# A change to a kernel

A Trainium2 kernel in raw Bass. Each change is traced through the code before it is run; then its result is given, and at the end why.

## The inputs

From the reference program:

~~~python
kernel_name = 'mk_conv_preact_d4_conv_nchw64_r2_b1ac08'
~~~

The reference program's inputs, by name, type and shape:

~~~text
x: float32 [32, 32, 56, 56]
L0_conv_W: float32 [56, 56]
L1_conv_spatial_weight: float32 [25]
L2_conv_w: float32 [1, 1, 3]
L3_conv_temperature: float32 [4, 1, 1]
L3_conv_w_qkv: float32 [160, 32]
L3_conv_w_dw3: float32 [160, 1, 3, 3]
L3_conv_w_dw5: float32 [160, 1, 5, 5]
L3_conv_w_dw7: float32 [160, 1, 7, 7]
L3_conv_w_fuse: float32 [160, 480]
L3_conv_b_fuse: float32 [160]
L3_conv_w_proj: float32 [32, 32]
~~~

## The kernel

This version passes the check below. Parts that the changes do not touch are left out, as marked.

~~~python
from contextlib import ExitStack
import numpy as np
import concourse.bass as bass
from concourse import mybir
B, C, H, W = 32, 32, 56, 56
N = H * W
P = 128
TB = P // C
T = B // TB
CS = C // 2
UB = P // CS
U = B // UB
# ... lines 13 to 15 left out
WP = W + 2 * R3
# ... lines 17 to 19 left out
NF = 4
SEG = N // NF
# ... lines 22 to 27 stand in the diff
        k = p
        while k >= 1:
            pieces, full = [], n // (2 * p)
            rem, base = n - full * 2 * p, full * 2 * p
# ... lines 32 to 50 left out
def size(piece):
    return piece[1] * piece[4] * piece[6]
def pair_views(buf, piece, unit):
    base, nb, sb, j0, ng, sg, w, d = piece
    u = unit
    if sg == 0:
        if sb == 0:
            lo = (base + j0) * u
            return buf[:, lo:lo + w * u], buf[:, lo + d * u:lo + (d + w) * u]
        r = buf[:, base * u:(base + nb * sb) * u].rearrange("p (b r) -> p b r", r=sb * u)
        return r[:, :, j0 * u:(j0 + w) * u], r[:, :, (j0 + d) * u:(j0 + d + w) * u]
    if sb == 0:
        r = buf[:, (base + j0) * u:(base + j0 + ng * sg) * u].rearrange(
            "p (g two k) -> p g two k", two=2, k=w * u)
        return r[:, :, 0, :], r[:, :, 1, :]
    r = buf[:, base * u:(base + nb * sb) * u].rearrange("p (b r) -> p b r", r=sb * u)
    r = r[:, :, j0 * u:(j0 + ng * sg) * u].rearrange("p b (g two k) -> p b g two k", two=2, k=w * u)
    return r[:, :, :, 0, :], r[:, :, :, 1, :]
def packed_view(buf, at, piece, unit):
    _, nb, sb, _, ng, sg, w, _ = piece
    r = buf[:, at * unit:(at + size(piece)) * unit]
    if sg == 0:
        return r if sb == 0 else r.rearrange("p (b k) -> p b k", b=nb)
    if sb == 0:
        return r.rearrange("p (g k) -> p g k", g=ng)
    return r.rearrange("p (b g k) -> p b g k", b=nb, g=ng)
def placed(stages):
    out, at = [], 0
    for pieces in stages:
        rows, here = [], 0
        for piece in pieces:
# ... lines 82 to 86 left out
ROW_NET, ROW_PAIRS = placed(network(N))
IMG_NET, IMG_PAIRS = placed(network(H))
TMP = max(max(n for _, _, n in ROW_NET), W * max(n for _, _, n in IMG_NET))
# ... lines 90 to 92 left out
def program(nc, x, wdct_t, keep, ident_in, same_batch, same_head, shifts, sw, gate_w, temp,
# ... lines 94 to 97 left out
    with ctx:
# ... lines 99 to 117 left out
        x3_u = x3d.rearrange("(u b c) n -> u b c n", b=UB, c=C)
        out_u = out.rearrange("(u b c) n -> u b c n", b=UB, c=C)
        out_tb = out.rearrange("(t b c) n -> t b c n", b=TB, c=C)
# ... lines 121 to 131 stand in the diff
        bias = sb("bias", [P, 2])
        tempc = sb("tempc", [P, 1])
        small = sb("small", [P, 64])
        stats = sb("stats", [P, 7, 6])
        psum = ctx.enter_context(nc.psum_tensor("psum", [P, 8, 512], f32))
# ... lines 137 to 143 stand in the diff
            if name not in sems:
                sems[name] = ctx.enter_context(nc.semaphore(name))
            return sems[name]
        round_done = sem("round_done")
        go = {n: sem("go_" + n) for n in ("pe", "act", "dve", "pool")}
        def end_round(eng, name):
            eng.drain().then_inc(round_done, 1)
            eng.wait_ge(go[name], 1)
            eng.sem_clear(go[name])
        def close_round(sp, used):
            sp.wait_ge(round_done, len(go))
            for s in used:
                sp.sem_clear(s)
            sp.sem_clear(round_done)
            for n in go:
                sp.sem_inc(go[n], 1)
        def newton(link, root, square, spare):
            link(nc.vector.tensor_tensor(spare, root, root, ALU.mult))
            link(nc.vector.scalar_tensor_tensor(out=spare, in0=spare, scalar=-0.5, in1=square,
                                                op0=ALU.mult, op1=ALU.mult))
            link(nc.vector.scalar_tensor_tensor(out=root, in0=spare, scalar=1.5, in1=root,
                                                op0=ALU.add, op1=ALU.mult))
        s_const, s_rows, s_imgw, s_img, s_ydct = (sem(n) for n in (
            "s_const", "s_rows", "s_imgw", "s_img", "s_ydct"))
        s_chain, s_sq_in, s_sq_out = sem("s_chain"), sem("s_sq_in"), sem("s_sq_out")
        s_dct1, s_dct1c, s_dct2, s_dct2c = (sem(n) for n in ("s_dct1", "s_dct1c", "s_dct2", "s_dct2c"))
        s_taps, s_wmm, s_wcp = sem("s_taps"), sem("s_wmm"), sem("s_wcp")
        s_zero, s_norm = sem("s_zero"), sem("s_norm")
        setup_sems = [s_const, s_rows, s_imgw, s_img, s_ydct, s_chain, s_sq_in, s_sq_out,
# ... lines 173 to 178 stand in the diff
        gwc = take(st, 3)
        shf = take(st, 3 * P).rearrange("p (j m) -> p j m", j=3)
        wdct = take(st, H)
# ... lines 182 to 191 left out
        wqz = [take(st, 4 * P).rearrange("p (j m) -> p j m", j=4) for _ in range(2)]
# ... lines 193 to 205 stand in the diff
                for a, b, d in ((0, 9, dw3), (9, 34, dw5), (34, 83, dw7)):
                    sp.dma_start(dws[g][0:cn, a:b], d[c0:c0 + cn, :]).then_inc(s_const, 16)
            sp.wait_ge(s_zero, 1)
            for g, (c0, cn) in enumerate(parts):
                for j in range(4):
                    sp.dma_start(wqz[g][0:cn, j, C * j:C * j + C], wqkv[c0:c0 + cn, :]).then_inc(s_const, 16)
            for b in range(TB):
                sp.dma_start(projm[C * b:C * b + C, C * b:C * b + C], proj_t).then_inc(s_const, 16)
            for c in range(2):
                sp.dma_start(rows2[B * c:B * c + B, :], x.rearrange("(b c) n -> b c n", c=C)[:, c, :]).then_inc(s_rows, 16)
# ... lines 216 to 225 left out
        def setup_vector(dve):
            done = [0]
            def link(ins):
                done[0] += 1
                ins.then_inc(s_chain, 1)
                dve.wait_ge(s_chain, done[0])
# ... lines 232 to 290 left out
        def setup_tensor(pe):
# ... lines 292 to 309 left out
            for g in range(NG):
# ... lines 311 to 313 left out
                for j in range(4):
                    dx = 4 * (g % 2) + j
                    if dx < 7:
                        for q, (_, cn) in enumerate(parts):
                            mm.append((wqz[q][0:cn, j, :], fs[q][0:cn, (g // 2) * 7 + dx, :]))
# ... lines 319 to 348 stand in the diff
        A_INIT = sem("a_init")
        def rect(v, r0, rows, dh, dw):
            return v[:, r0 + dh:r0 + dh + rows, R1 + dw:R1 + dw + W]
        def img3(v):
            return v.rearrange("p (h w) -> p h w", w=W)
        def a_sync(sp, t):
            sp.dma_start(xt, x_t[t]).then_inc(a_x, 16)
            for b in range(TB):
                sp.dma_start(yt[C * b:C * b + 2, :], ydct_t[t, b]).then_inc(a_y, 16)
            sp.wait_ge(a_x3, 1)
            sp.dma_start(x3_t[t], xt).then_inc(a_st, 16)
            sp.wait_ge(a_xp, 1)
            sp.dma_start(xpad_t[t], xp).then_inc(a_st, 16)
            sp.wait_ge(a_st, 32)
        def a_pool(pool):
            for g in range(24):
# ... lines 365 to 371 stand in the diff
                                        ALU.mult).then_inc(a_q, 1)
        def a_vector(dve):
            done, norms = [0], [0]
            def link(ins):
                done[0] += 1
                ins.then_inc(a_ch, 1)
                dve.wait_ge(a_ch, done[0])
            def group_norm(dst):
# ... lines 380 to 387 left out
                newton(link, small[:, 4:5], small[:, 2:3], small[:, 5:6])
                return nc.vector.tensor_scalar(dst, img3(xt), small[:, 0:1], small[:, 4:5], ALU.subtract, ALU.mult)
            dve.wait_ge(a_x, 16)
# ... lines 391 to 416 stand in the diff
                if g >= 2:
                    dve.wait_ge(a_dot, g - 1)
                nc.vector.tensor_tensor(img3(prd[g % 2]), rect(xn, r0, EH, 0, 0), rect(xn, r0, EH, dh, dw),
                                        ALU.mult).then_inc(a_pr, 1)
            products(0)
            for g in range(24):
# ... lines 423 to 431 left out
                for i in range(4):
                    rows = min(8, EH - 8 * i)
# ... lines 434 to 458 left out
            dve.wait_ge(a_e, 1)
            link(nc.vector.tensor_scalar_add(small[:, 14:15], small[:, 13:14], 1.0))
            link(nc.vector.reciprocal(small[:, 15:16], small[:, 14:15]))
            nc.vector.scalar_tensor_tensor(out=img3(xt), in0=xi, scalar=small[:, 15:16], in1=img3(xt),
                                           op0=ALU.mult, op1=ALU.add).then_inc(a_x3, 1)
            dve.wait_ge(a_x3, 1)
            group_norm(xpi).then_inc(a_xp, 1)
        def a_scalar(act):
            act.wait_ge(a_sqi, 1)
# ... lines 468 to 476 stand in the diff
                if i == 2:
                    act.wait_ge(a_yc, 1)
# ... lines 479 to 497 stand in the diff
                if g + 1 < 24:
                    dots(g + 1)
                if g == 12:
                    pe.wait_ge(a_half, 1)
# ... lines 502 to 512 left out
                last.then_inc(a_acc, 1)
            pe.wait_ge(a_yv, 1)
            nc.tensor.matmul(psum[:, 7, 0:1], convm[:, :], small[:, 12:13], start=True, stop=True).then_inc(a_yc, 1)
        def a_init(dve):
# ... lines 517 to 520 left out
            nc.vector.memset(xp, 0.0)
# ... lines 522 to 539 stand in the diff
            for d in range(2):
                for s, (at, _, n) in enumerate(IMG_NET):
                    q = d * SI + s
# ... lines 543 to 592 stand in the diff
        st = [NWD * (N + TMP)]
        cx = [take(st, WP * WP) for _ in range(2)]
        co = [[take(st, N), take(st, N)] for _ in range(2)]
        WORD_AT = [1, 2, 3, 4]
        CROWS = 8
# ... lines 598 to 624 stand in the diff
                    for m, (o0, on) in enumerate(parts):
                        if n >= 2:
                            pe.wait_ge(c_ev, n - 1)
                        for g in range(NG):
                            y0, x0 = CROWS * r + g // 2, 4 * (g % 2)
                            last = nc.tensor.matmul(psum[0:on, n % 2, 0:CROWS * W], wt[:, g, o0:o0 + on],
# ... lines 631 to 639 stand in the diff
                        if b >= 2 and r == 0 and m == 0:
                            act.wait_ge(c_st[b % 2], 80)
                        nc.scalar.activation(co[b % 2][m][0:on, 448 * r:448 * r + 448], psum[0:on, n % 2, 0:448],
                                             ACT.Identity, bias=bias[0:on, m:m + 1]).then_inc(c_ev, 1)
# ... lines 644 to 659 stand in the diff
            for s, (at, _, n) in enumerate(ROW_NET):
# ... lines 661 to 730 stand in the diff
        eam = [take(st, NF * P) for _ in range(2)]
# ... lines 732 to 738 stand in the diff
            def load(k, a):
                for i in range(2):
                    sp.dma_start(eqk[i], words_t[1 + 2 * a + i, ts[k]]).then_inc(es[k]["qk"], 16)
            load(0, 0)
            sp.dma_start(ev, words_t[0, ts[0]]).then_inc(es[0]["v"], 16)
            for k, t in enumerate(ts):
                e = es[k]
                for _ in range(18):
                    yield
                sp.wait_ge(e["tr"], 2 * NM)
                load(k, 1)
                for _ in range(E_SLOTS - 4 - 18):
                    yield
                sp.wait_ge(e["oc"], 16)
                sp.dma_start(prod_t[t], eo1).then_inc(e["st"], 16)
                if k + 1 < len(ts):
                    load(k + 1, 0)
                    sp.dma_start(ev, words_t[0, ts[k + 1]]).then_inc(es[k + 1]["v"], 16)
                for _ in range(4):
                    yield
            for k in range(len(ts)):
                sp.wait_ge(es[k]["st"], 16)
        def e_scalar(act, tiles):
            for k in range(tiles):
# ... lines 763 to 765 left out
                for a in range(2):
# ... lines 767 to 780 left out
                    for i in range(2):
                        for f in range(NF):
                            v = segment(eqk[i], a == 0, f)
                            ins = nc.scalar.activation(v, v, ACT.Copy, scale=rn_c[:, NF * i + f:NF * i + f + 1])
                        ins.then_inc(e["sc"], 1)
                        yield
                    for i in range(2 * NM):
# ... lines 788 to 792 left out
                        nc.scalar.activation(eqt[i // NM][0:TC, at:at + 4, :],
                                             psum[0:TC, n % 2, 0:512].rearrange("p (a m) -> p a m", m=P),
                                             ACT.Copy).then_inc(e["trc"], 1)
                        if i % 2:
                            yield
                    for f in range(NF):
                        n = NF * a + f
                        yield
# ... lines 801 to 806 stand in the diff
                                             ACT.Copy).then_inc(e["ptc"], 1)
                        yield
                for n in range(8):
                    act.wait_ge(e["o"], n + 1)
                    at = n // 2 * SEG + n % 2 * 392
                    nc.scalar.activation(eo1[:, at:at + 392], psum[:, 6 + n % 2, 0:392], ACT.Copy).then_inc(e["oc"], 1)
# ... lines 813 to 816 left out
        def e_vector(dve, tiles):
            for k in range(tiles):
                e = es[k]
                done = [0]
                def link(ins):
                    done[0] += 1
                    ins.then_inc(e["ch"], 1)
                    dve.wait_ge(e["ch"], done[0])
                for a in range(2):
# ... lines 826 to 834 left out
                    for f in range(NF):
                        n = NF * a + f
                        w = eam[n % 2]
# ... lines 838 to 847 stand in the diff
                        nc.vector.tensor_scalar_mul(w, w, small[:, 50:51]).then_inc(e["p"], 1)
                        yield
# ... lines 850 to 918 left out
        def back_masks(sp, net, unit, where, q0=0, beside=iter(())):
# ... lines 920 to 944 left out
        def back_vector(dve, net, unit, bufs, tmps, q0=0, beside=iter(())):
            for i, (_, rows, _) in enumerate(reversed(net)):
                q = q0 + i
                for w in range(2):
                    dve.wait_ge(f_cp[w], q + 1)
                    dve.wait_ge(f_mld[w][q % 2], 16 * (q // 2 + 1))
                    for piece, at in rows:
                        lo, hi = pair_views(bufs[w], piece, unit)
# ... lines 953 to 955 left out
                for w in range(2):
                    dve.wait_ge(f_lo[w], q + 1)
                    for piece, at in rows:
                        lo, hi = pair_views(bufs[w], piece, unit)
# ... lines 960 to 964 left out
        st = [0]
# ... lines 966 to 1011 left out
        st = [0]
# ... lines 1013 to 1041 left out
        def g_vector(dve):
# ... lines 1043 to 1045 left out
            for w in range(2):
                dve.wait_ge(f_hi[w], 2 * SI)
                nc.vector.tensor_tensor(gx[w], gx[w], gw[1][w], ALU.add).then_inc(f_add, 1)
# ... lines 1049 to 1051 left out
        def _(sp):
            setup_sync(sp)
            close_round(sp, setup_sems)
            close_round(sp, [A_INIT])
# ... lines 1056 to 1075 stand in the diff
            f_sync(sp, FR - 1, iter(()))
            close_round(sp, f_sems)
            with sp.Fori(0, GR) as r:
                g_sync(sp, r)
                close_round(sp, f_sems)
        @block.gpsimd
        def _(pool):
            end_round(pool, "pool")
            end_round(pool, "pool")
# ... lines 1085 to 1097 stand in the diff
            with pool.Fori(0, GR):
                end_round(pool, "pool")
        @block.scalar
        def _(act):
            setup_scalar(act)
            end_round(act, "act")
            end_round(act, "act")
# ... lines 1105 to 1123 stand in the diff
                end_round(act, "act")
            f_scalar(act, iter(()))
# ... lines 1126 to 1130 left out
        def _(dve):
# ... lines 1132 to 1136 left out
                a_vector(dve)
                end_round(dve, "dve")
# ... lines 1139 to 1152 stand in the diff
                end_round(dve, "dve")
            f_vector(dve, iter(()))
# ... lines 1155 to 1159 left out
        def _(pe):
            setup_tensor(pe)
            end_round(pe, "pe")
            end_round(pe, "pe")
# ... lines 1164 to 1177 stand in the diff
                e_tensor(pe, 2)
                f_tensor(pe)
# ... lines 1180 to 1184 left out
def kernel(**inputs):
# ... lines 1186 to 1188 left out
    rows = np.arange(P)
# ... lines 1190 to 1215 left out
    for name, a in arrays.items():
        a = np.ascontiguousarray(a)
        given[f"in_{name}"] = a
        args.append(nc.dram_tensor(f"in_{name}", a.shape, mybir.dt.from_np(a.dtype), kind="ExternalInput").ap())
    args.append(nc.dram_tensor("out_0", (B * C, N), mybir.dt.float32, kind="ExternalOutput").ap())
# ... lines 1221 to 1223 left out
~~~

## The check

Each version is built for the chip and then run in the instruction-level simulator with its race detector on. The run must end, and the outputs must be finite and agree with the reference within bounds. A version can fail by a data race, a semaphore race, a deadlock, NaN or inf, wrong values, a read of memory that it has not written, or a refusal by the build. The simulator fills memory that was never written with NaN and refuses most reads of bytes that still belong to an earlier tile. The race detector takes semaphore waits and drains, with what follows from them, as order. Queue order serves between TensorE's matmuls and transposes, except in the row-tile case below; on another engine it does not order a compute instruction's write after an earlier compute instruction's read, whatever the distance. It also counts as data races, when nothing orders them, two engines on one PSUM bank and 32-partition quadrant, reads included; two matmuls from different row tiles of one tiling mode into one bank and quadrant; and two Pool instructions in which different Q7 cores both read or both write the same 16 partitions, the cores being counted from each operand's start partition. A wait on an engine's compute instruction covers its earlier compute instructions. Most reads of SBUF or PSUM bytes last written under another tensor's name are refused, padding included.

## Change 1, to the kernel above

~~~diff
--- before.py
+++ after.py
@@ -22,6 +22,7 @@
 TC = 112
 NM = SEG // TC
 EPS_GN = 1e-5
+ARENA = 48400
 def network(n):
     stages, p = [], 1
     while p < n:
@@ -121,11 +122,10 @@
         rd_tb = rd.rearrange("(t b c) n -> t b c n", b=TB, c=C)
         def sb(name, shape, dt=f32):
             return ctx.enter_context(nc.sbuf_tensor(name, shape, dt))
-        arena = sb("arena", [P, 47500])
+        arena = sb("arena", [P, ARENA])
         masks = sb("masks", [P, 4, TMP], u8)
         ident = sb("ident", [P, P])
-        ones4 = sb("ones4", [P, P])
-        head4 = sb("head4", [P, NF, P])
+        head1 = sb("head1", [P, P])
         convm = sb("convm", [P, P])
         wt = sb("wt", [P, NG, O])
         projm = sb("projm", [P, P])
@@ -137,7 +137,7 @@
         def take(state, cols):
             at = state[0]
             state[0] += cols
-            assert state[0] <= 47500, state
+            assert state[0] <= ARENA, state
             return arena[:, at:at + cols]
         sems = {}
         def sem(name):
@@ -173,6 +173,7 @@
                       s_dct1, s_dct1c, s_dct2, s_dct2c, s_taps, s_wmm, s_wcp, s_zero, s_norm]
         st = [0]
         diag = take(st, 25 * P).rearrange("p (k m) -> p k m", k=25)
+        ones4 = take(st, P)
         a_free = st[0]
         swc = take(st, 25)
         keep_f = take(st, 2 * 8 * W)
@@ -193,13 +194,11 @@
         parts = [(0, P), (P, O - P)]
         fs = [f_lo, f_hi]
         def setup_sync(sp):
-            for dst, src in ((ident[:, :], ident_in), (ones4[:, :], same_batch), (wdct[0:H, :], wdct_t),
+            for dst, src in ((ident[:, :], ident_in), (ones4, same_batch), (head1[:, :], same_head), (wdct[0:H, :], wdct_t),
                              (swc, sw), (gwc, gate_w), (shf, shifts.rearrange("j p m -> p j m")),
                              (tempc[:, :], temp), (bias[:, 0:1], bias_in[0:P, :]),
                              (bias[0:O - P, 1:2], bias_in[P:O, :]), (keep_f[0:H].rearrange("p (c i j) -> p c i j", c=2, i=8), keep)):
                 sp.dma_start(dst, src).then_inc(s_const, 16)
-            for f in range(NF):
-                sp.dma_start(head4[:, f, :], same_head).then_inc(s_const, 16)
             for g, (c0, cn) in enumerate(parts):
                 for j in range(3):
                     sp.dma_start(fz[g][0:cn, j, :], fuse_t[j * O + c0:j * O + c0 + cn, :]).then_inc(s_const, 16)
@@ -319,30 +318,37 @@
                 for n, (a, b) in enumerate(mm):
                     last = nc.tensor.matmul(psum[:, g % 4, 0:O], a, b, start=(n == 0), stop=(n == len(mm) - 1))
                 last.then_inc(s_wmm, 1)
-        CONSTS = 10 + NF + 2 * 6 + 8 + TB
+        CONSTS = 11 + 2 * 6 + 8 + TB
         NWD = 5
         a_x, a_y, a_st = sem("a_x"), sem("a_y"), sem("a_st")
         a_ch, a_sqi, a_sqo, a_norm = sem("a_ch"), sem("a_sqi"), sem("a_sqo"), sem("a_norm")
         a_sq, a_n2, a_nrm, a_rn = sem("a_sq"), sem("a_n2"), sem("a_nrm"), sem("a_rn")
+        a_wide, a_rt, a_rni, a_sp = sem("a_wide"), sem("a_rt"), sem("a_rni"), sem("a_sp")
         a_g0, a_q, a_pr, a_dot, a_s, a_g, a_acc, a_half = (sem(n) for n in (
             "a_g0", "a_q", "a_pr", "a_dot", "a_s", "a_g", "a_acc", "a_half"))
         a_yv, a_yc, a_e, a_x3, a_xp = sem("a_yv"), sem("a_yc"), sem("a_e"), sem("a_x3"), sem("a_xp")
         a_sems = [a_x, a_y, a_st, a_ch, a_sqi, a_sqo, a_norm, a_sq, a_n2, a_nrm, a_rn, a_g0, a_q, a_pr, a_dot,
-                  a_s, a_g, a_acc, a_half, a_yv, a_yc, a_e, a_x3, a_xp]
+                  a_s, a_g, a_acc, a_half, a_yv, a_yc, a_e, a_x3, a_xp, a_wide, a_rt, a_rni, a_sp]
         st = [a_free]
         xt = take(st, N)
         yt = take(st, N)
         xn = take(st, HP * HP).rearrange("p (h w) -> p h w", w=HP)
         rn = take(st, HP * HP).rearrange("p (h w) -> p h w", w=HP)
         EH = H // 2 + R1
+        w_at = st[0]
         both = take(st, 2 * EH * W)
         prd = [both[:, 0:EH * W], both[:, EH * W:]]
-        nn = both[:, 0:N]
         qq = [take(st, EH * W) for _ in range(2)]
         ss = [take(st, HP * HP).rearrange("p (h w) -> p h w", w=HP) for _ in range(2)]
+        g_at = st[0]
         gg = [take(st, N // 2) for _ in range(4)]
         xp = take(st, XPN)
         g0 = take(st, N)
+        NB = N // TC
+        n2 = psum[0:TC, 7, 0:NB * TB]
+        nr, nt = (take(st, NB * TB)[0:TC] for _ in range(2))
+        spread = NB * TB * C
+        wide = [arena[0:TC, at:at + spread].rearrange("p (k c) -> p k c", c=C) for at in (w_at, g_at)]
         xi = xn[:, R1:R1 + H, R1:R1 + W]
         rni = rn[:, R1:R1 + H, R1:R1 + W]
         xpi = xp[:, 0:WP * WP].rearrange("p (h w) -> p h w", w=WP)[:, R3:R3 + H, R3:R3 + W]
@@ -365,7 +371,7 @@
                 dh, dw = HALF_TAPS[g % 12]
                 r0 = (H // 2) * (g // 12)
                 if g == 0:
-                    pool.wait_ge(a_rn, 1)
+                    pool.wait_ge(a_rni, 7)
                 if g >= 2:
                     pool.wait_ge(a_s, g - 1)
                 nc.gpsimd.tensor_tensor(img3(qq[g % 2]), rect(rn, r0, EH, 0, 0), rect(rn, r0, EH, dh, dw),
@@ -391,26 +397,19 @@
             dve.wait_ge(a_y, 16 * TB)
             link(nc.vector.tensor_tensor(xt, xt, yt, ALU.add))
             group_norm(xi).then_inc(a_norm, 1)
-            dve.wait_ge(a_nrm, 7)
-            link(nc.vector.tensor_scalar_max(nn, nn, 1e-18))
-            link(nc.vector.reciprocal(nn, nn))
-            link(nc.vector.tensor_tensor(g0, nn, nn, ALU.mult))
+            dve.wait_ge(a_nrm, 1)
+            link(nc.vector.tensor_scalar_max(nr, nr, 1e-18))
+            link(nc.vector.reciprocal(nr, nr))
+            newton(link, nr, n2, nt)
+            link(nc.vector.tensor_tensor(nt, nr, nr, ALU.mult))
+            nc.vector.scalar_tensor_tensor(out=nt, in0=nt, scalar=1e8, in1=n2, op0=ALU.min,
+                                           op1=ALU.mult).then_inc(a_rn, 1)
             for i in range(7):
-                c = slice(448 * i, 448 * i + 448)
-                last = nc.vector.scalar_tensor_tensor(out=g0[:, c], in0=g0[:, c], scalar=-0.5,
-                                                      in1=psum[:, i, 0:448], op0=ALU.mult, op1=ALU.mult)
-            link(last)
-            nc.vector.scalar_tensor_tensor(out=rni, in0=img3(g0), scalar=1.5, in1=img3(nn),
-                                           op0=ALU.add, op1=ALU.mult).then_inc(a_rn, 1)
-            dve.wait_ge(a_rn, 1)
-            link(nc.vector.tensor_tensor(img3(g0), rni, rni, ALU.mult))
-            for i in range(7):
-                c = slice(448 * i, 448 * i + 448)
-                last = nc.vector.scalar_tensor_tensor(out=g0[:, c], in0=g0[:, c], scalar=1e8,
-                                                      in1=psum[:, i, 0:448], op0=ALU.min, op1=ALU.mult)
-            link(last)
-            nc.vector.scalar_tensor_tensor(out=img3(g0), in0=img3(g0), scalar=1.0, in1=xi,
-                                           op0=ALU.add, op1=ALU.mult).then_inc(a_g0, 1)
+                dve.wait_ge(a_sp, i + 1)
+                rows = slice(8 * i, 8 * i + 8)
+                nc.vector.scalar_tensor_tensor(out=img3(g0)[:, rows, :],
+                                               in0=psum[:, i, 0:448].rearrange("p (h w) -> p h w", w=W), scalar=1.0,
+                                               in1=xi[:, rows, :], op0=ALU.add, op1=ALU.mult).then_inc(a_g0, 1)
             def products(g):
                 dh, dw = HALF_TAPS[g % 12]
                 r0 = (H // 2) * (g // 12)
@@ -468,9 +467,15 @@
             nc.scalar.activation(small[:, 3:4], small[:, 2:3], ACT.Sqrt).then_inc(a_sqo, 1)
             act.wait_ge(a_norm, 1)
             nc.scalar.activation(img3(g0), xi, ACT.Square).then_inc(a_sq, 1)
+            act.wait_ge(a_n2, 1)
+            nc.scalar.activation(nr, n2, ACT.Sqrt).then_inc(a_nrm, 1)
+            act.wait_ge(a_rn, 1)
+            for v, out_ in ((nr, wide[0]), (nt, wide[1])):
+                nc.scalar.activation(out_, v.unsqueeze(2).to_broadcast([TC, NB * TB, C]), ACT.Copy).then_inc(a_wide, 1)
             for i in range(7):
-                act.wait_ge(a_n2, i + 1)
-                nc.scalar.activation(nn[:, 448 * i:448 * i + 448], psum[:, i, 0:448], ACT.Sqrt).then_inc(a_nrm, 1)
+                act.wait_ge(a_rt, i + 1)
+                nc.scalar.activation(rni[:, 8 * i:8 * i + 8, :],
+                                     psum[:, i, 0:448].rearrange("p (h w) -> p h w", w=W), ACT.Copy).then_inc(a_rni, 1)
             for i in (2, 3):
                 act.wait_ge(a_sqi, i)
                 nc.scalar.activation(small[:, 3:4], small[:, 2:3], ACT.Sqrt).then_inc(a_sqo, 1)
@@ -479,19 +484,31 @@
                     nc.scalar.activation(small[:, 13:14], psum[:, 7, 0:1], ACT.Exp, scale=-1.0).then_inc(a_e, 1)
         def a_tensor(pe):
             pe.wait_ge(a_sq, 1)
-            for i in range(7):
-                nc.tensor.matmul(psum[:, i, 0:448], ones4[:, :], g0[:, 448 * i:448 * i + 448],
-                                 start=True, stop=True).then_inc(a_n2, 1)
+            for k in range(NB):
+                last = nc.tensor.matmul(n2[:, TB * k:TB * k + TB], g0[:, TC * k:TC * k + TC], ones4[:, 0::C],
+                                        start=True, stop=True)
+            last.then_inc(a_n2, 1)
+            for q, done_ in enumerate((a_rt, a_sp)):
+                pe.wait_ge(a_wide, q + 1)
+                for i in range(7):
+                    if q:
+                        pe.wait_ge(a_rni, i + 1)
+                    for j in range(4):
+                        k = 4 * i + j
+                        last = nc.tensor.transpose(psum[:, i, TC * j:TC * j + TC],
+                                                   wide[q][:, TB * k:TB * k + TB, :].rearrange("p b c -> p (b c)"),
+                                                   ident[0:TC, 0:TC])
+                    last.then_inc(done_, 1)
             def dots(g):
                 pe.wait_ge(a_pr, g + 1)
                 if g:
                     pe.wait_ge(a_s, g)
                 for i in range(4):
                     n = W * min(8, EH - 8 * i)
-                    last = nc.tensor.matmul(psum[:, 4 + i, 0:n], ones4[:, :], prd[g % 2][:, 448 * i:448 * i + n],
+                    last = nc.tensor.matmul(psum[:, 4 + i, 0:n], ones4, prd[g % 2][:, 448 * i:448 * i + n],
                                             start=True, stop=True)
                 last.then_inc(a_dot, 1)
-            pe.wait_ge(a_g0, 1)
+            pe.wait_ge(a_g0, 7)
             dots(0)
             for g in range(24):
                 dh, dw = HALF_TAPS[g % 12]
@@ -522,18 +539,16 @@
             nc.vector.memset(yt, 1e-8).then_inc(A_INIT, 1)
             dve.wait_ge(A_INIT, 1)
         b_in, b_out, b_mst = sem("b_in"), sem("b_out"), [sem(f"b_mst{i}") for i in range(3)]
-        b_cp, b_mk, b_lo, b_hi, b_xp = sem("b_cp"), sem("b_mk"), sem("b_lo"), sem("b_hi"), sem("b_xp")
-        b_turn = sem("b_turn")
-        b_sems = [b_in, b_out, *b_mst, b_cp, b_mk, b_lo, b_hi, b_xp, b_turn]
+        b_cp, b_mk, b_hi, b_xp = sem("b_cp"), sem("b_mk"), sem("b_hi"), sem("b_xp")
+        b_sems = [b_in, b_out, *b_mst, b_cp, b_mk, b_hi, b_xp]
         st = [0]
         bx = take(st, XPN)
         bxi = bx[:, 0:WP * WP].rearrange("p (h w) -> p h w", w=WP)[:, R3:R3 + H, R3:R3 + W]
         bk = [take(st, N), take(st, N)]
-        btmp = take(st, TMP)
         SI = len(IMG_NET)
         def turned(v):
             return v.rearrange("p (h w) -> p w h", w=W)
-        def b_sync(sp, u):
+        def b_sync(sp, u, beside):
             for b in range(UB):
                 sp.dma_start(bx[CS * b:CS * b + CS, :], xpad_u[u, b, 0:CS]).then_inc(b_in, 16)
             count = [0, 0, 0]
@@ -543,50 +558,77 @@
                     sp.wait_ge(b_mk, q + 1)
                     sp.dma_start(img_masks[2 * u + d, :, at * W:(at + n) * W], masks[:, q % 3, 0:n * W]).then_inc(b_mst[q % 3], 16)
                     count[q % 3] += 1
+                    if q % 3 == 2:
+                        next(beside, None)
             sp.wait_ge(b_xp, 1)
             for b in range(UB):
                 sp.dma_start(xpad_u[u, b, 0:CS], bx[CS * b:CS * b + CS, :]).then_inc(b_out, 16)
+            for _ in beside:
+                pass
             for i in range(3):
                 sp.wait_ge(b_mst[i], 16 * count[i])
             sp.wait_ge(b_out, 16 * UB)
-        def b_scalar(act):
+        def unpaired(rows, n):
+            free = set(range(n))
+            for (base, nb, sb_, j0, ng, sg, w, d), _ in rows:
+                for b in range(nb):
+                    for g in range(ng):
+                        for i in range(w):
+                            low = base + b * sb_ + j0 + g * sg + i
+                            free -= {low, low + d}
+            runs = []
+            for i in sorted(free):
+                if runs and runs[-1][1] == i:
+                    runs[-1][1] = i + 1
+                else:
+                    runs.append([i, i + 1])
+            return runs
+        def b_scalar(act, beside):
             act.wait_ge(b_in, 16 * UB)
-            nc.scalar.activation(img3(bk[0]), bxi, ACT.Copy).then_inc(b_turn, 1)
+            nc.scalar.activation(img3(bk[0]), bxi, ACT.Copy).then_inc(b_cp, 1)
             for d in range(2):
                 if d == 1:
                     act.wait_ge(b_hi, SI)
-                    nc.scalar.activation(img3(bk[1]), turned(bk[0]), ACT.Copy).then_inc(b_turn, 1)
-                act.wait_ge(b_turn, d + 1)
+                    act.wait_ge(b_cp, SI + 1)
+                    nc.scalar.activation(img3(bk[0]), turned(bk[SI % 2]), ACT.Copy).then_inc(b_cp, 1)
                 for s, (_, rows, _) in enumerate(IMG_NET):
                     q = d * SI + s
-                    if q:
+                    act.wait_ge(b_cp, q + 1 + d)
+                    if s:
                         act.wait_ge(b_hi, q)
-                    for piece, at in rows:
-                        last = nc.scalar.activation(packed_view(btmp, at, piece, W),
-                                                    pair_views(bk[d], piece, W)[0], ACT.Copy)
-                    last.then_inc(b_cp, 1)
+                    src, dst = bk[s % 2], bk[1 - s % 2]
+                    runs = unpaired(rows, H)
+                    for i, (lo, hi) in enumerate(runs):
+                        ins = nc.scalar.activation(dst[:, W * lo:W * hi], src[:, W * lo:W * hi], ACT.Copy)
+                    if runs:
+                        ins.then_inc(b_cp, 1)
+                    else:
+                        act.sem_inc(b_cp, 1)
+                    if q % 3 == 2:
+                        next(beside, None)
             act.wait_ge(b_hi, 2 * SI)
-            nc.scalar.activation(bxi, turned(bk[1]), ACT.Copy).then_inc(b_xp, 1)
+            act.wait_ge(b_cp, 2 * SI + 2)
+            nc.scalar.activation(bxi, turned(bk[SI % 2]), ACT.Copy).then_inc(b_xp, 1)
+            for _ in beside:
+                pass
         def b_vector(dve):
             for d in range(2):
                 for s, (_, rows, _) in enumerate(IMG_NET):
                     q = d * SI + s
-                    dve.wait_ge(b_cp, q + 1)
+                    src, dst = bk[s % 2], bk[1 - s % 2]
+                    dve.wait_ge(b_cp, q + 1 + d)
+                    if q:
+                        dve.wait_ge(b_hi, q)
                     if q >= 3:
                         dve.wait_ge(b_mst[q % 3], 16 * (q // 3))
                     for piece, at in rows:
-                        last = nc.vector.tensor_tensor(packed_view(masks[:, q % 3, :], at, piece, W),
-                                                       packed_view(btmp, at, piece, W),
-                                                       pair_views(bk[d], piece, W)[1], ALU.is_gt)
+                        lo, hi = pair_views(src, piece, W)
+                        last = nc.vector.tensor_tensor(packed_view(masks[:, q % 3, :], at, piece, W), lo, hi, ALU.is_gt)
                     last.then_inc(b_mk, 1)
-                    for piece, at in rows:
-                        lo, hi = pair_views(bk[d], piece, W)
-                        last = nc.vector.tensor_tensor(lo, packed_view(btmp, at, piece, W), hi, ALU.min)
-                    last.then_inc(b_lo, 1)
-                    dve.wait_ge(b_lo, q + 1)
-                    for piece, at in rows:
-                        lo, hi = pair_views(bk[d], piece, W)
-                        last = nc.vector.tensor_tensor(hi, packed_view(btmp, at, piece, W), hi, ALU.max)
+                    for op, side in ((ALU.min, 0), (ALU.max, 1)):
+                        for piece, at in rows:
+                            lo, hi = pair_views(src, piece, W)
+                            last = nc.vector.tensor_tensor(pair_views(dst, piece, W)[side], lo, hi, op)
                     last.then_inc(b_hi, 1)
         c_in, c_mm, c_ev, c_st = [sem("c_in0"), sem("c_in1")], sem("c_mm"), sem("c_ev"), [sem("c_st0"), sem("c_st1")]
         c_sems = [*c_in, c_mm, c_ev, *c_st]
@@ -598,27 +640,27 @@
         CCH = H // CROWS
         xpad_tb = xpad.rearrange("(t b c) n -> t b c n", b=TB, c=C)
         words_tb = words.rearrange("w (t b c) n -> w t b c n", b=TB, c=C)
-        def c_sync(sp, t):
+        def c_sync(sp, t, bs):
             def load(b):
                 for j in range(4):
                     sp.dma_start(cx[b % 2][C * j:C * j + C, :],
-                                 xpad_tb[t, b, :, j:j + WP * WP]).then_inc(c_in[b % 2], 16)
-            load(0)
-            load(1)
-            for b in range(TB):
+                                 xpad_tb[t, bs[b], :, j:j + WP * WP]).then_inc(c_in[b % 2], 16)
+            for b in range(min(2, len(bs))):
+                load(b)
+            for b in range(len(bs)):
                 for _ in range(2 * CCH + (b == 0)):
                     yield
                 sp.wait_ge(c_ev, 2 * CCH * (b + 1))
-                if b + 2 < TB:
+                if b + 2 < len(bs):
                     load(b + 2)
                 for wi, w in enumerate(WORD_AT):
-                    sp.dma_start(words_tb[w, t, b], co[b % 2][0][C * wi:C * wi + C, :]).then_inc(c_st[b % 2], 16)
-                sp.dma_start(words_tb[0, t, b], co[b % 2][1][0:C, :]).then_inc(c_st[b % 2], 16)
-            for i in range(2):
-                sp.wait_ge(c_st[i], 16 * 5 * 2)
-        def c_tensor(pe):
+                    sp.dma_start(words_tb[w, t, bs[b]], co[b % 2][0][C * wi:C * wi + C, :]).then_inc(c_st[b % 2], 16)
+                sp.dma_start(words_tb[0, t, bs[b]], co[b % 2][1][0:C, :]).then_inc(c_st[b % 2], 16)
+            for i in range(min(2, len(bs))):
+                sp.wait_ge(c_st[i], 16 * 5 * ((len(bs) + 1 - i) // 2))
+        def c_tensor(pe, images):
             n = 0
-            for b in range(TB):
+            for b in range(images):
                 pe.wait_ge(c_in[b % 2], 64 * (b // 2 + 1))
                 xv = cx[b % 2].rearrange("p (h w) -> p h w", w=WP)
                 for r in range(CCH):
@@ -631,9 +673,9 @@
                                                     xv[:, y0:y0 + CROWS, x0:x0 + W], start=(g == 0), stop=(g == NG - 1))
                         last.then_inc(c_mm, 1)
                         n += 1
-        def c_scalar(act):
+        def c_scalar(act, images):
             n = 0
-            for b in range(TB):
+            for b in range(images):
                 for r in range(CCH):
                     for m, (o0, on) in enumerate(parts):
                         act.wait_ge(c_mm, n + 1)
@@ -644,16 +686,60 @@
                         n += 1
                         yield
         d_ld = [sem(f"d_ld{w}") for w in range(NWD)]
-        d_cp = [sem(f"d_cp{w}") for w in range(NWD)]
-        d_hi = [sem(f"d_hi{w}") for w in range(NWD)]
+        d_cp = [sem(f"d_cp{w}") for w in range(3)]
+        d_hi = [sem(f"d_hi{w}") for w in range(3)]
         d_mst = [sem(f"d_mst{i}") for i in range(3)]
         d_mk, d_lo, d_plo, d_st = sem("d_mk"), sem("d_lo"), sem("d_plo"), sem("d_st")
         d_sems = [*d_ld, *d_cp, *d_hi, *d_mst, d_mk, d_lo, d_plo, d_st]
         st = [0]
-        dw_ = [take(st, N) for _ in range(NWD)]
-        dtmp = [take(st, TMP) for _ in range(NWD)]
+        dall = take(st, NWD * N).rearrange("p (w n) -> p w n", w=NWD)
+        dtmps = take(st, NWD * TMP).rearrange("p (w n) -> p w n", w=NWD)
+        dw_ = [dall[:, w, :] for w in range(NWD)]
+        DUOS = ((1, 3), (3, 5))
         SR = len(ROW_NET)
-        def d_sync(sp, t, beside):
+        def together(piece):
+            return piece[2] == 0 or piece[5] == 0 or piece[6] == 1
+        def duo_views(piece, w0, w1):
+            base, nb, sb_, j0, ng, sg, w, d = piece
+            ws = slice(w0, w1)
+            if sg == 0 and sb_ == 0:
+                lo = base + j0
+                return dall[:, ws, lo:lo + w], dall[:, ws, lo + d:lo + d + w]
+            if sb_ == 0:
+                v = dall[:, ws, base + j0:base + j0 + ng * sg].rearrange("p w (g two k) -> p w g two k", two=2, k=w)
+                return v[:, :, :, 0, :], v[:, :, :, 1, :]
+            v = dall[:, ws, base:base + nb * sb_].rearrange("p w (b r) -> p w b r", r=sb_)
+            if sg == 0:
+                return v[:, :, :, j0:j0 + w], v[:, :, :, j0 + d:j0 + d + w]
+            return v[:, :, :, j0:j0 + ng * sg:2], v[:, :, :, j0 + d:j0 + d + ng * sg:2]
+        def duo_packed(at, piece, w0, w1):
+            _, nb, sb_, _, ng, sg, w, _ = piece
+            v = dtmps[:, w0:w1, at:at + size(piece)]
+            if sg == 0:
+                return v if sb_ == 0 else v.rearrange("p w (b k) -> p w b k", b=nb)
+            if sb_ == 0:
+                return v.rearrange("p w (g k) -> p w g k", g=ng)
+            return v.rearrange("p w (b g) -> p w b g", b=nb)
+        def duo_mask(mask, at, piece, w0, w1):
+            _, nb, sb_, _, ng, sg, w, _ = piece
+            v = mask[:, at:at + size(piece)]
+            if sg == 0:
+                v = v if sb_ == 0 else v.rearrange("p (b k) -> p b k", b=nb)
+            elif sb_ == 0:
+                v = v.rearrange("p (g k) -> p g k", g=ng)
+            else:
+                v = v.rearrange("p (b g) -> p b g", b=nb)
+            return v.unsqueeze(1).to_broadcast([P, w1 - w0, *v.shape[1:]])
+        def parts_of(rows, w0, w1):
+            for piece, at in rows:
+                if w1 - w0 > 1 and together(piece):
+                    yield (*duo_views(piece, w0, w1), lambda m, q=piece, a=at: duo_mask(m, a, q, w0, w1),
+                           duo_packed(at, piece, w0, w1))
+                else:
+                    for w in range(w0, w1):
+                        yield (*pair_views(dall[:, w, :], piece, 1), lambda m, q=piece, a=at: packed_view(m, a, q, 1),
+                               packed_view(dtmps[:, w, :], at, piece, 1))
+        def d_sync(sp, t, beside, slots=1):
             for w in range(NWD):
                 sp.dma_start(dw_[w], words_t[w, t]).then_inc(d_ld[w], 16)
             count = [0, 0, 0]
@@ -661,70 +747,71 @@
                 sp.wait_ge(d_mk, s + 1)
                 sp.dma_start(row_masks[t, :, at:at + n], masks[:, s % 3, 0:n]).then_inc(d_mst[s % 3], 16)
                 count[s % 3] += 1
-                if s < 2 or s >= 4:
-                    next(beside, None)
+                if slots > 1 or s < 2 or s >= 4:
+                    for _ in range(slots):
+                        next(beside, None)
             for _ in beside:
                 pass
             for w in range(NWD):
-                sp.wait_ge(d_hi[w], SR)
+                sp.wait_ge(d_hi[(w + 1) // 2], SR)
                 sp.dma_start(words_t[w, t], dw_[w]).then_inc(d_st, 16)
             for i in range(3):
                 sp.wait_ge(d_mst[i], 16 * count[i])
             sp.wait_ge(d_st, 16 * NWD)
-        def d_scalar(act, beside):
+        def d_scalar(act, beside, slots=1):
             for s, (_, rows, _) in enumerate(ROW_NET):
-                for w in range(NWD):
+                for k, (w0, w1) in enumerate(((0, 1), *DUOS)):
                     if s == 0:
-                        act.wait_ge(d_ld[w], 16)
+                        for w in range(w0, w1):
+                            act.wait_ge(d_ld[w], 16)
                     else:
-                        act.wait_ge(d_hi[w], s)
-                    for piece, at in rows:
-                        last = nc.scalar.activation(packed_view(dtmp[w], at, piece, 1),
-                                                    pair_views(dw_[w], piece, 1)[0], ACT.Copy)
-                    last.then_inc(d_cp[w], 1)
-                if s >= 2:
-                    next(beside, None)
+                        act.wait_ge(d_hi[k], s)
+                    for lo, _, _, packed in parts_of(rows, w0, w1):
+                        last = nc.scalar.activation(packed, lo, ACT.Copy)
+                    last.then_inc(d_cp[k], 1)
+                if slots > 1 or s >= 2:
+                    for _ in range(slots):
+                        next(beside, None)
             for _ in beside:
                 pass
-        def d_vector(dve):
+        def d_vector(dve, beside=iter(())):
             for s, (_, rows, _) in enumerate(ROW_NET):
                 mask = masks[:, s % 3, :]
                 dve.wait_ge(d_cp[0], s + 1)
                 if s >= 3:
                     dve.wait_ge(d_mst[s % 3], 16 * (s // 3))
-                for piece, at in rows:
-                    last = nc.vector.tensor_tensor(packed_view(mask, at, piece, 1), packed_view(dtmp[0], at, piece, 1),
-                                                   pair_views(dw_[0], piece, 1)[1], ALU.is_gt)
+                for _, hi, mview, tmp in parts_of(rows, 0, 1):
+                    last = nc.vector.tensor_tensor(mview(mask), tmp, hi, ALU.is_gt)
                 last.then_inc(d_mk, 1)
-                for piece, at in rows:
-                    lo, hi = pair_views(dw_[0], piece, 1)
-                    last = nc.vector.tensor_tensor(lo, packed_view(dtmp[0], at, piece, 1), hi, ALU.min)
+                for lo, hi, _, tmp in parts_of(rows, 0, 1):
+                    last = nc.vector.tensor_tensor(lo, tmp, hi, ALU.min)
                 last.then_inc(d_lo, 1)
                 dve.wait_ge(d_mk, s + 1)
-                for w in range(1, NWD):
-                    dve.wait_ge(d_cp[w], s + 1)
-                    for piece, at in rows:
-                        lo, hi = pair_views(dw_[w], piece, 1)
-                        last = nc.vector.copy_predicated(lo, packed_view(mask, at, piece, 1), hi)
+                for k, (w0, w1) in enumerate(DUOS):
+                    dve.wait_ge(d_cp[k + 1], s + 1)
+                    for lo, hi, mview, _ in parts_of(rows, w0, w1):
+                        last = nc.vector.copy_predicated(lo, mview(mask), hi)
                 last.then_inc(d_plo, 1)
+                next(beside, None)
                 dve.wait_ge(d_lo, s + 1)
-                for piece, at in rows:
-                    lo, hi = pair_views(dw_[0], piece, 1)
-                    last = nc.vector.tensor_tensor(hi, packed_view(dtmp[0], at, piece, 1), hi, ALU.max)
+                for lo, hi, _, tmp in parts_of(rows, 0, 1):
+                    last = nc.vector.tensor_tensor(hi, tmp, hi, ALU.max)
                 last.then_inc(d_hi[0], 1)
                 dve.wait_ge(d_plo, s + 1)
-                for w in range(1, NWD):
-                    for piece, at in rows:
-                        lo, hi = pair_views(dw_[w], piece, 1)
-                        last = nc.vector.copy_predicated(hi, packed_view(mask, at, piece, 1), packed_view(dtmp[w], at, piece, 1))
-                    last.then_inc(d_hi[w], 1)
-        E_HALF = 2 + 1 + 1 + 2 + NM + 3 * NF
-        E_SLOTS = 64
+                for k, (w0, w1) in enumerate(DUOS):
+                    for _, hi, mview, tmp in parts_of(rows, w0, w1):
+                        last = nc.vector.copy_predicated(hi, mview(mask), tmp)
+                    last.then_inc(d_hi[k + 1], 1)
+                next(beside, None)
+            for _ in beside:
+                pass
+        E_HALF = 2 + 1 + 1 + 2 + NM + 4 * NF
+        E_SLOTS = 74
         E_NAMES = ("qk", "v", "ssq", "rt", "rn", "sc", "tr", "trc", "a", "am", "ex", "p", "pt", "ptc", "o", "oc",
                    "st", "ch")
         es = [{n: sem(f"e{k}_{n}") for n in E_NAMES} for k in range(2)]
         e_sems = [x for k in range(2) for x in es[k].values()]
-        st = [2 * (N + TMP) + 4 * N]
+        st = [NWD * (N + TMP)]
         ev = take(st, N)
         eqk = [take(st, N) for _ in range(2)]
         eqt = [take(st, NF * NM * P).rearrange("p (k m) -> p k m", m=P) for _ in range(2)]
@@ -732,7 +819,7 @@
         ept = [take(st, NF * NF * P).rearrange("p (k m) -> p k m", m=P) for _ in range(2)]
         eo1 = take(st, N)
         ss_c, rt_c, rn_c, sp_c = small[:, 0:8], small[:, 8:16], small[:, 16:24], small[:, 24:32]
-        heads = head4[:, :, :].rearrange("p a m -> p (a m)")
+        heads = head1[:, :].unsqueeze(1).to_broadcast([P, NF, P])
         def segment(v, boxed, f):
             return v[:, f * SEG:(f + 1) * SEG] if boxed else v.rearrange("p (n f) -> p f n", f=NF)[:, f, :]
         def e_sync(sp, ts):
@@ -801,6 +888,7 @@
                         act.wait_ge(e["am"], n + 1)
                         nc.scalar.activation(eam[n % 2], eam[n % 2], ACT.Exp, scale=tempc[:, 0:1]).then_inc(e["ex"], 1)
                         yield
+                        yield
                         act.wait_ge(e["pt"], n + 1)
                         nc.scalar.activation(ept[a][:, 4 * f:4 * f + 4, :],
                                              psum[:, 4 + n % 2, :].rearrange("p (a m) -> p a m", m=P),
@@ -838,10 +926,13 @@
                         dve.wait_ge(e["a"], n + 1)
                         if n >= 2:
                             dve.wait_ge(e["pt"], n - 1)
-                        nc.vector.tensor_tensor(w, psum[:, 2 + n % 2, :], heads, ALU.mult).then_inc(e["am"], 1)
+                        w3 = w.rearrange("p (a m) -> p a m", m=P)
+                        nc.vector.tensor_tensor(w3, psum[:, 2 + n % 2, :].rearrange("p (a m) -> p a m", m=P), heads,
+                                                ALU.mult).then_inc(e["am"], 1)
+                        yield
                         yield
                         dve.wait_ge(e["ex"], n + 1)
-                        link(nc.vector.tensor_tensor(w, w, heads, ALU.mult))
+                        link(nc.vector.tensor_tensor(w3, w3, heads, ALU.mult))
                         link(nc.vector.tensor_reduce(small[:, 48:49], w, AX.X, ALU.add))
                         link(nc.vector.tensor_scalar_add(small[:, 49:50], small[:, 48:49], 1.0))
                         link(nc.vector.reciprocal(small[:, 50:51], small[:, 49:50]))
@@ -1056,20 +1147,18 @@
             with sp.Fori(0, T) as t:
                 a_sync(sp, t)
                 close_round(sp, a_sems)
-            with sp.Fori(0, U) as u:
-                b_sync(sp, u)
-                close_round(sp, b_sems)
-            for _ in c_sync(sp, 0):
-                pass
-            close_round(sp, c_sems)
+            b_sync(sp, 0, iter(()))
+            close_round(sp, b_sems)
+            with sp.Fori(1, U - 1) as u:
+                b_sync(sp, u, c_sync(sp, 0, (u - 1,)))
+                close_round(sp, b_sems + c_sems)
+            b_sync(sp, U - 1, c_sync(sp, 0, (2, 3)))
+            close_round(sp, b_sems + c_sems)
             with sp.Fori(0, T - 1) as t:
-                d_sync(sp, t, c_sync(sp, t + 1))
+                d_sync(sp, t, c_sync(sp, t + 1, range(TB)))
                 close_round(sp, c_sems + d_sems)
-            d_sync(sp, T - 1, iter(()))
-            close_round(sp, d_sems)
-            for _ in e_sync(sp, (0, 1)):
-                pass
-            close_round(sp, e_sems)
+            d_sync(sp, T - 1, e_sync(sp, (0, 1)), slots=2)
+            close_round(sp, d_sems + e_sems)
             with sp.Fori(0, FR - 1) as r:
                 f_sync(sp, r, e_sync(sp, (r * 2 + 2, r * 2 + 3)))
                 close_round(sp, e_sems + f_sems)
@@ -1085,13 +1174,8 @@
             with pool.Fori(0, T):
                 a_pool(pool)
                 end_round(pool, "pool")
-            with pool.Fori(0, U):
+            with pool.Fori(0, U + T):
                 end_round(pool, "pool")
-            end_round(pool, "pool")
-            with pool.Fori(0, T - 1):
-                end_round(pool, "pool")
-            end_round(pool, "pool")
-            end_round(pool, "pool")
             with pool.Fori(0, FR - 1):
                 end_round(pool, "pool")
             end_round(pool, "pool")
@@ -1105,19 +1189,17 @@
             with act.Fori(0, T):
                 a_scalar(act)
                 end_round(act, "act")
-            with act.Fori(0, U):
-                b_scalar(act)
+            b_scalar(act, iter(()))
+            end_round(act, "act")
+            with act.Fori(1, U - 1):
+                b_scalar(act, c_scalar(act, 1))
                 end_round(act, "act")
-            for _ in c_scalar(act):
-                pass
+            b_scalar(act, c_scalar(act, 2))
             end_round(act, "act")
             with act.Fori(0, T - 1):
-                d_scalar(act, c_scalar(act))
+                d_scalar(act, c_scalar(act, TB))
                 end_round(act, "act")
-            d_scalar(act, iter(()))
-            end_round(act, "act")
-            for _ in e_scalar(act, 2):
-                pass
+            d_scalar(act, e_scalar(act, 2), slots=2)
             end_round(act, "act")
             with act.Fori(0, FR - 1):
                 f_scalar(act, e_scalar(act, 2))
@@ -1139,14 +1221,10 @@
             with dve.Fori(0, U):
                 b_vector(dve)
                 end_round(dve, "dve")
-            end_round(dve, "dve")
             with dve.Fori(0, T - 1):
                 d_vector(dve)
                 end_round(dve, "dve")
-            d_vector(dve)
-            end_round(dve, "dve")
-            for _ in e_vector(dve, 2):
-                pass
+            d_vector(dve, e_vector(dve, 2))
             end_round(dve, "dve")
             with dve.Fori(0, FR - 1):
                 f_vector(dve, e_vector(dve, 2))
@@ -1164,14 +1242,15 @@
             with pe.Fori(0, T):
                 a_tensor(pe)
                 end_round(pe, "pe")
-            with pe.Fori(0, U):
+            end_round(pe, "pe")
+            with pe.Fori(1, U - 1):
+                c_tensor(pe, 1)
                 end_round(pe, "pe")
-            c_tensor(pe)
+            c_tensor(pe, 2)
             end_round(pe, "pe")
             with pe.Fori(0, T - 1):
-                c_tensor(pe)
+                c_tensor(pe, TB)
                 end_round(pe, "pe")
-            end_round(pe, "pe")
             e_tensor(pe, 2)
             end_round(pe, "pe")
             with pe.Fori(0, FR - 1):
~~~

### Trace

1. The hunks in order.
 - ARENA is 48400. `ones4` moves into the arena after `diag`. `head4` becomes `head1`. CONSTS changes.
 - Phase A: the pixel norms are built pixel-major in PSUM bank 7 (`n2`) and in the arena (`nr`, `nt`), widened into `wide`, and transposed back through banks 0–6. New semaphores are a_wide, a_rt, a_rni, a_sp.
 - Phase B: the sort ping-pongs `bk[0]`/`bk[1]`. ACT copies unpaired rows. `btmp`, b_lo, b_turn go.
 - Phase C takes an image list and runs beside B.
 - Phase D: words are handled in pairs through `dall`/`dtmps`, and d_cp, d_hi have three entries.
 - Phase E runs beside the last D. It gains one yield per f, E_SLOTS is 74, and its arena start is 23520.
 - The round loops of all five engines follow.

2. SBUF space. TMP is 1568 (half of 3136; 28 rows of 56 for images).
 - In bytes per partition: arena 193600, masks 6272, ident/head1/convm/projm 2048, wt 14·160·4 = 8960, bias, tempc, small and stats 436. The sum is 211316.
 - The Trainium skill's SBUF page gives about 208 KiB usable, 212992. It fits by about 1,500.
 - E ends at 23520+3136+6272+7168+1024+4096+3136 = 48352, below 48400.
 - Setup fitted 47500 and grows by 128 columns.

3. Constants. The first tuple has 11 entries, then 2·(3+3), 8 and TB, which equals `11 + 2 * 6 + 8 + TB`. `ones4` is at columns 3200–3328, below `a_free`, so phase A's buffers do not cover it. The printed uses after setup are in A only.

4. Phase A norms. NB = 28. Matmul k has K=128, M=112, moving operand `ones4[:, 0::C]` of 4 columns, and output `n2[:, 4k:4k+4]`. Each starts fresh in bank 7; clearing written-bits leaves earlier data, as the PSUM page of the Trainium skill says.
 - ACT waits a_n2 1, writes `nr`, a_nrm. DVE waits it, and every Newton step is linked. Each DVE instruction has one PSUM tensor (`n2`) and one from SBUF, which is legal.
 - a_rn follows `nt`; ACT then widens both.

5. Does `wide[0]` collide? It spans 16800–20384, so it covers `both` and 224 columns of `qq[0]`. Pool writes qq after `pool.wait_ge(a_rni, 7)`, which follows a_rt 7, hence all reads of wide[0]. DVE writes prd after a_sp 7, which PE posts later still. `wide[1]`, 30720–34304, lies inside gg. Writers of gg are left out, but the gates they hold come from dots, and dots wait `a_g0, 7`, after a_sp 7.

6. Banks. Transposes put [112,128] into [128,112] at 112j of bank i; k = 4i+j covers pixels 448i+112j. The second pass waits `a_rni, i + 1` before overwriting bank i, so ACT has read it. DVE reads bank i after a_sp i+1. Bank 7's readers finish before a_rn, and dots(0) writes banks 4–7 only after a_g0 7. Closed. Values keep the old formula: min(r²,1e8)·n², plus 1, times x.

7. Phase B counters. The first copy gives b_cp 1. Stage q of d=0 waits q+1 and raises to q+2; SI = 21. The turn waits b_hi 21 and b_cp 22, and makes 23; q=21, d=1 waits 21+1+1 = 23. The last stage makes 44 = 2·SI+2, which the closing wait asks for.
 - First stage: all 56 rows are paired, runs is empty, `act.sem_inc(b_cp, 1)` fires. Could this sequencer increment overtake an ACT copy? ACT has just waited its own b_cp, so nothing of it is pending.

8. B hazards. Stage q writes the buffer that stage q−1 read. DVE waits b_hi q (own reads) and b_cp q+1+d (ACT's reads and its unpaired writes). ACT waits b_hi q. At d=1, s=0 ACT writes bk[1], which the turn read; `act.wait_ge(b_cp, q + 1 + d)` covers that read. After 21 stages data is in bk[1] = bk[SI % 2]. `unpaired` subtracts low and low+d, so ACT and DVE write disjoint rows. Mask slots keep their b_mst waits.

9. C beside B. Rounds u=1,2 take images 0,1; the last takes 2,3. Batches 0–7 were sorted in round 0, while round u≥1 touches batches from 8. B's arena ends near 10.1k, C begins at 23520; B uses no PSUM.
 - Waits: one image gives c_st[0] 80 = 16·5·1; two give 80 each; four give 160.
 - Deadlock? Sync's first slot follows mask q=2, which needs DVE only; DVE never waits on C. Sync makes 14 nexts against 15 yields, so the c_ev wait falls in the drain after b_xp, and ACT drains too. No cycle.

10. D pairs. d_hi index (w+1)//2 gives 0,1,1,2,2. ACT waits both loads of a duo at s=0. DVE waits d_cp[k+1], posts d_plo once, and waits it before writing hi. ACT overwrites dtmp only after d_hi[k] reaches s.
 - Shapes: duo views have at most three free dims ([2,g,k], [2,b,w], [2,b,g]), the number that pair_views already gives these instructions; pieces needing four go word by word.
 - Does the stride-2 hi slice overrun? For k=1 in a standard Batcher merge, j0=1, ng=p−1: the end is 1+1+2(p−1) = 2p = sb_. In bounds. The body of `network` is partly left out.

11. E beside the last D. Row stages number 1+…+12 = 78, so 156 slots against 148. E reads words of tiles 0 and 1, finished earlier; D works on tile 7. Arenas split at 23520.
 - Per f, DVE slot 0 posts am, ACT slot 1 takes it, DVE slot 2 takes ex, ACT slot 3 takes pt: each depends on an earlier slot. DVE's stage s slots need only copies that ACT issued before its own stage s slots.
 - Sync at slot 18 (stage 9) waits tr 14; while it blocks, DVE can run through stage 12, beyond the slots needed. Slot 70 waits for oc similarly.
 - How F consumes the longer generator is left out.

12. Rounds after A: SP 1+2+1+7+1 = 12; Pool U+T = 12; ACT, DVE and PE also 12. Removed semaphores leave the close lists too.

13. No fault was found. The riskiest new access is the in-turn reuse of bk[0]/bk[1] by ACT and DVE; `dve.wait_ge(b_cp, q + 1 + d)` with `b_hi, q` closes it. Remaining doubt lies in unseen F slots and in `network`'s hidden pieces. The forecast is a pass.

Verdict before the run: it passes the check (chance of passing: 80 in 100).

### Result

The version passed the check.

## Why change 1 passed

A near version failed with a data race:

~~~text
RaceCondition: Single-core race (core 0)
READ(arena) without proper synchronization with prior op WRITE(arena) which is Activation instruction #211, but this READ is only synchronized with Activation instructions through #210.
Prior Instruction I-3588 : ACT Activation wait:S[b_hi]>=20 out=[dt.float32@arena_set+6984:[[48400, 128], [1, 56]]] in=[dt.float32@arena_set+3848:[[48400, 128], [1, 56]], 0, 1, 0] func=ActivationFunctionType.Copy 
Current Instruction I-3591 : ACT Activation wait:S[b_hi]>=21 out=[dt.float32@arena_set+3848:[[48400, 128], [1, 3136]]] in=[dt.float32@arena_set+6984:[[48400, 128], [1, 56], [56, 56]], 0, 1, 0] func=ActivationFunctionType.Copy  update:S[b_cp]++1
~~~

From that version to this one:

~~~diff
--- before.py
+++ after.py
@@ -590,4 +590,5 @@
                 if d == 1:
                     act.wait_ge(b_hi, SI)
+                    act.wait_ge(b_cp, SI + 1)
                     nc.scalar.activation(img3(bk[0]), turned(bk[SI % 2]), ACT.Copy).then_inc(b_cp, 1)
                 for s, (_, rows, _) in enumerate(IMG_NET):
@@ -607,4 +608,5 @@
                         next(beside, None)
             act.wait_ge(b_hi, 2 * SI)
+            act.wait_ge(b_cp, 2 * SI + 2)
             nc.scalar.activation(bxi, turned(bk[SI % 2]), ACT.Copy).then_inc(b_xp, 1)
             for _ in beside:
~~~

Phase B's ping-pong could break most easily where ScalarE turns the image. At stage q = 20 of d = 0, ACT copies unpaired rows into `bk[1]` while DVE writes the other rows there. The turn then reads all of `bk[1]`.

`act.wait_ge(b_hi, SI)` proves only DVE's part: DVE entered that stage after b_cp 21, which counts ACT's work through the previous stage. ACT's own last copies raise b_cp to 22, and `act.wait_ge(b_cp, SI + 1)` waits for exactly that.

The near version lacked this line. Its message names the pair: I-3588, waiting b_hi 20, writes 56 columns at arena 6984 (row 0 of `bk[1]`); I-3591, waiting b_hi 21, reads 56 by 56 columns from 6984. The second added line, `act.wait_ge(b_cp, 2 * SI + 2)`, guards the same pattern before `bxi` is written: the last stage makes b_cp 44. The message stops at the first race, so that second one was not run.

The deciding rule comes from the message and the task's check: another engine's semaphore orders ACT's read after ACT's earlier write only where that engine's waits, with what follows from them, cover that write. The Trainium skill's VectorE page agrees that a same-engine read after write needs a wait; its measurements there are mainly on VectorE. A simulator pass shows nothing about the chip.

The trace in hindsight. The forecast was right. Step 7 decided it: it counts b_cp to 22 at the turn and 44 at the closing wait, the two values the near version did not wait for. It treats them as counter arithmetic and does not state the hazard; step 13 credits DVE's wait as the closing line instead.

Three sentences are false, though no conclusion rests on them. Step 8 says that ACT writes `bk[1]` at d=1, s=0, but by step 7 `runs` is empty in a first stage: ACT only increments b_cp there, DVE alone writes `bk[1]`, and `dve.wait_ge(b_cp, q + 1 + d)` covers the turn's read. Step 9 says that mask q=2 needs DVE only, but DVE's stage 2 also waits for b_cp 3, which ACT raises in its stage 1, before its first slot. Step 4 gives every DVE instruction one PSUM tensor, but the max, the reciprocal and the squarings read none; the rule is at most one.

Step 5 leaves gg's writers, step 10 the body of `network`, and step 11 how F consumes the longer generator to unseen code. The pass settles, for the simulator, the doubts about F's slots and the hidden pieces.

To carry over. When an in-place stage becomes a ping-pong in which two engines fill one buffer, check that the next reader waits for both writers, its own engine's earlier copies included.
